# A change to a kernel

A Trainium2 kernel in raw Bass. Each change is traced through the code before it is run; then its result is given, and at the end why.

## The inputs

From the reference program:

~~~python
kernel_name = 'mk_macaron_d1_jaxref_r4_24a286'
~~~

The reference program's inputs, by name, type and shape:

~~~text
L0_attn_x: float32 [2, 2048, 256]
L0_attn_Wq: float32 [256, 256]
L0_attn_bq: float32 [256]
L0_attn_Wk: float32 [256, 256]
L0_attn_bk: float32 [256]
L0_attn_Wv: float32 [256, 256]
L0_attn_bv: float32 [256]
L0_attn_Wo: float32 [256, 256]
L0_attn_bo: float32 [256]
L0_ffn_gate_w: float32 [16, 256]
L0_ffn_Wg: float32 [16, 512, 256]
L0_ffn_Wu: float32 [16, 512, 256]
L0_ffn_Wd: float32 [16, 256, 512]
L0_ffn_Ws_g: float32 [512, 256]
L0_ffn_Ws_u: float32 [512, 256]
L0_ffn_Ws_d: float32 [256, 512]
~~~

## The kernel

This version passes the check below. Parts that the changes do not touch are left out, as marked.

~~~python
from contextlib import ExitStack
import numpy as np
B, S, D = 2, 2048, 256
N = B * S
P = 128
NT = N // P
TPB = S // P
NQ = NT // 4
E, F = 16, 512
CAP = S * 2 // E
H, HD = 16, 16
VW = HD + 1
DC = D // P
FC = F // P
# ... lines 15 to 33 left out
class Signal:
# ... lines 35 to 39 left out
    def done(self, ins):
        self.part(ins, self.by)
    def bump(self, eng):
        eng.sem_inc(self.sem, self.by)
        self.total += self.by
    def at(self, n):
        return self.sem, self.base + int(n * self.by)
    def wait(self, eng, n):
        if n > 0:
            eng.wait_ge(*self.at(n))
class Steps:
    def __init__(self, sem, names):
        self.sem, self.names, self.K = sem, names, len(names)
        self.at = {n: k for k, n in enumerate(names)}
# ... lines 54 to 58 left out
    def wait(self, eng, name, i, d=0):
        v = self.value(name, i, d)
        if isinstance(v, int) and v <= 0:
            return
        eng.wait_ge(self.sem, v)
    def done(self, ins, name):
        assert self.names[self.next] == name, (self.names[self.next], name)
        self.next = (self.next + 1) % self.K
        ins.then_inc(self.sem, 1)
    def skip(self, eng, i, names):
        first = self.at[names[0]]
        v = i * self.K + first
        if v > 0:
            eng.wait_ge(self.sem, v)
# ... lines 73 to 75 left out
        eng.sem_inc(self.sem, len(names))
def passes(eng, n, body, tail=1):
    body(0)
    if n > tail + 1:
        with eng.Fori(1, n - tail) as i:
# ... lines 81 to 83 left out
class Program:
# ... lines 85 to 103 left out
        at = self.nc.sbuf_base + -self.nc.sbuf_base % 32
# ... lines 105 to 108 left out
    def settle(self, eng):
        eng.sem_inc(self.settled, 1)
# ... lines 111 to 121 left out
    def load_stack(self, eng, dst, a, b, head, sem):
        tab, ds = self.head_rows(a, b), self.bass.ds
        for lo, n in ((0, 2 * HD), (2 * HD, HD)) if a == 0 else ((0, HD), (HD, 2 * HD)):
            eng.dma_start(dst[lo:lo + n, :].bitcast(self.f32), tab[0:n, ds(head - b * H, 1), :]).then_inc(sem, 16)
# ... lines 126 to 129 left out
    def load_constants(self, st):
# ... lines 131 to 158 left out
        with self.scope() as t, nc.Block() as blk:
# ... lines 160 to 175 left out
            def _(dve):
# ... lines 177 to 191 left out
                dve.tensor_tensor(self.gate[:, :, at + E:at + 2 * E], gate[:, :, :], self.gate[:, :, at:at + E].bitcast(self.f32),
                                  ALU.subtract).then_inc(s_cast, 1)
                dve.wait_ge(s_cast, 3)
    def ffn(self, x, out, first=0, ready=0, lead=False):
        nc, ALU, ACT, AX, bass = self.nc, self.ALU, self.ACT, self.AX, self.bass
        f32, f32r, bf16 = self.f32, self.f32r, self.bf16
        J, NI, W = NQ, NQ + E, 4 * P
        KN = 6
        with self.scope() as t, nc.Block() as blk:
            KB = 1024
# ... lines 202 to 205 left out
            raw = [t.sb("raw_g", [P, DC, F]), t.sb("raw_u", [P, DC, F])]
            columns_at = [region(f"columns{h}", 32 * KB) for h in range(2)]
            raw.append(t.sb("raw_d", [P, FC, D]))
            assert nc.sbuf_base == base + XQ_AT
            hidden_at = region("hidden", 32 * KB)
            weights_at.append(region("weights1", 24 * KB))
            XT = [columns_at[h]("XT", [P, J, DC, W], f32r) for h in range(2)]
            wts = [weights_at[k]("wts", [P, 6, DC * F], f32r) for k in range(2)]
            xn_all = weights_at[0]("xn", [P, KN, 4, D], f32)
            hT = [hidden_at(f"hT{h}", [P, 2, FC, W], f32r, 16 * KB * h) for h in range(2)]
            xq_all = hidden_at("xq", [P, J, 4, D], f32)
            gl, hf = t.sb("gl", [P, 2, W]), t.sb("hf", [P, 2, W])
            eo = t.sb("eo", [P, 2, 4, D])
            xr = t.sb("xr", [P, 2, 4, ROW])
            wt = t.sb("wt", [P, 2, 4])
            scores = t.sb("scores", [P, 4, B, 4, E])
            rows = t.sb("rows", [P, 4, P])
            idx = t.sb("idx", [P, E, B, CAP // P], self.i32)
            st6, mv = t.sb("st6", [P, 2, 4, 6]), t.sb("mv", [P, 2, 4, 2])
            std, rstd, shift = (t.sb(n_, [P, 2, 4]) for n_ in ("std", "rstd", "shift"))
            mx = t.sb("mx", [P, NT])
            cand, either, drop = (t.sb(n_, [P, 1], self.i32) for n_ in ("cand", "either", "drop"))
            ge, cnt = t.sb("ge", [P, 4 * P], bf16), t.sb("cnt", [P, 1])
            pGU = t.ps("pGU", [P, 4, W])
            pD = t.ps("pD", [P, 2, 2, D])
            pX, pC = t.ps("pX", [P, W]), t.ps("pC", [P, W])
            spare = xr[:, :, :, :].rearrange("p k q w -> p k (q w)")
            lg, dif, ex = (spare[:, k, o:o + NT * E].rearrange("p (t e) -> p t e", e=E)
                           for k, o in ((0, 0), (0, NT * E), (1, 0)))
            lgT = spare[:, 1, NT * E:NT * E + W]
            pL = lambda b: pD[:, b, :, :].rearrange("p r d -> p (r d)")
            by_tile = lambda b: (pX, pC)[b][:, :].rearrange("p (t h e) -> p t e h", h=2, e=E)
            pT = lambda q, c: pGU[:, 2 * (q % 2) + c, :]
            pG, pU = (lambda b: pGU[:, b, :]), (lambda b: pGU[:, 2 + b, :])
            turned = lambda c: (pX, pC)[c][:, :]
            held = lambda q: self.acc[:, 4 * (q % 4):4 * (q % 4) + 4, :]
            ring = lambda q: (q - (ready > 0)) % KN
            kept = [sum(ring(q) == k for q in range(ready, J)) for k in range(KN)]
            def xq(q):
                return held(q) if ready else (self.first_x if q < first else xq_all)[:, q, :, :]
            def xn(q):
                if q < ready:
                    return self.xn_ahead[:, q, :, :] if q < AHEAD else held(q)
                return xn_all[:, ring(q), :, :]
            def weight(k, w, h):
                return wts[k][:, 2 * w + h, :].rearrange("p (c f) -> p c f", c=FC if w == 2 else DC)
            slot = lambda s: 1 if s < J else s % 2
            column = lambda s: s if s < J else s % 2
            sig = self.counter
            s_x = [sig(f"x{q}", 16) for q in range(J)]
            s_raw = [sig(f"raw{w}", 16) for w in range(3)]
            s_stored = [sig(f"stored{k}", 16) for k in range(KN)]
            s_scores = sig("scores_stored", 16 * 4 * B)
            s_res = [sig(f"res{k}", 16) for k in range(2)]
            s_so = [sig(f"shared_out{k}", 16) for k in range(2)]
            s_rows = [sig(f"gathered{k}", 64) for k in range(2)]
            s_sc = [sig(f"scattered{k}", 64) for k in range(2)]
            s_lg, s_lgT = sig("pe_lg"), sig("act_lgT")
            s_LT, s_L, s_turned, s_T, s_G, s_U, s_D, s_tot, s_rpe = (sig("pe_" + n_) for n_ in
                ("LT", "L", "rows", "T", "G", "U", "D", "tot", "route"))
            s_std, s_xn, s_xh, s_ex, s_gelu, s_hh, s_wh = (sig("act_" + n_) for n_ in
                ("std", "xn", "xh", "ex", "gelu", "hh", "wh"))
# ... lines 268 to 274 stand in the diff
            search = {at: n for n, at in enumerate(hooks[:NBITS])}
            TE = TPB * E
            G = P // WQ
            NG = E // G
            FAR, ROUND = 4096.0, float(3 << 22)
            diag = t.sb("diag", [P, B * E])
            thr, need = t.sb("thr", [P, B, E]), t.sb("need", [P, B, E])
            gt, eq, sel = (t.sb(n_, [P, B, TPB, E], bf16) for n_ in ("gt", "eq", "sel"))
            TG = 4
            NTG = TPB // TG
            in_group = t.sb("in_group", [P, B, NTG, E], bf16)
            hi, lo = t.sb("hi", [P, B * TE], bf16), t.sb("lo", [P, B * TE], bf16)
            own = t.sb("own", [P, B, NG, WQ, G])
            found = t.sb("found", [P, B, NG, 2, G])
            best = t.sb("best", [P, 1], self.i32)
            rank, quot = spare[:, 0, 0:B * TE], spare[:, 0, B * TE:2 * B * TE]
            fits = spare[:, 1, 0:B * TE].rearrange("p (b t e) -> p b t e", b=B, e=E)
            mine = spare[:, 1, B * TE:2 * B * TE].rearrange("p (c w g) -> p c w g", w=8, g=G)
            hot_hi = columns_at[0]("hot_hi", [P, TPB * NG, WQ, G], self.f16)
            hot_lo = columns_at[0]("hot_lo", [P, WQ, TE], self.f16, 8 * KB)
            tok = columns_at[1]("tok", [P, WQ, TE], self.f16)
            flat = lambda a_: a_[:, :, :, :].rearrange("p b t e -> p (b t e)")
            by_expert = pC[:, 0:B * E].rearrange("p (b e) -> p b e", e=E)
            p_rank = pC[:, :].rearrange("p (b t e) -> p b t e", b=B, e=E)
            p_tok = pC[:, 0:NG * WQ * G].rearrange("p (n w) -> p n w", n=NG)
            linked = [0]
            by_four = lambda a_: a_.rearrange("p (j t) e -> p j t e", t=4)
            def link(v, m):
                linked[0] += 1
                s_v.done(m)
                s_v.wait(v, linked[0])
            def grouped(v, mask):
                with nc.allow_low_precision(reason="counts up to four"):
                    link(v, v.tensor_reduce(in_group[:, :, :, :].rearrange("p b g e -> p (b g) e"),
                                            mask[:, :, :, :].rearrange("p b (g r) e -> p (b g) e r", r=TG), AX.X, ALU.add))
            def thresholds(v):
                s_go.done(v.tensor_scalar(diag[:, :], self.pick, best[:, :].bitcast(f32), None, ALU.mult))
            def masks(v):
                v.wait_ge(*s_rpe.at(1))
                link(v, v.tensor_copy(thr[:, :, :], by_expert))
                for b in range(B):
                    tb = thr[:, b, :].unsqueeze(1).unsqueeze(1).to_broadcast([P, 4, 4, E])
                    v.tensor_tensor(by_four(gt[:, b, :, :]), scores[:, :, b, :, :], tb, ALU.is_gt)
                    m = v.tensor_tensor(by_four(eq[:, b, :, :]), scores[:, :, b, :, :], tb, ALU.is_equal)
                link(v, m)
                s_go.bump(v)
                grouped(v, eq)
            def needed(v):
                v.wait_ge(*s_rpe.at(2))
                s_go.done(v.tensor_scalar(need[:, :, :], by_expert, -1.0, float(CAP), ALU.mult, ALU.add))
            def select(v):
                v.wait_ge(*s_rpe.at(3))
                for b in range(B):
                    nb = need[:, b, :].unsqueeze(1).to_broadcast([P, TPB, E])
                    m = v.tensor_tensor(fits[:, b, :, :], p_rank[:, b, :, :], nb, ALU.is_le)
                link(v, m)
                link(v, v.tensor_tensor(flat(fits), flat(fits), flat(eq), ALU.mult))
                link(v, v.tensor_tensor(flat(sel), flat(fits), flat(gt), ALU.add))
                grouped(v, sel)
                s_go.bump(v)
            def slots(v):
# ... lines 336 to 339 left out
            def digits(v):
                link(v, v.tensor_scalar(quot, quot, ROUND, None, ALU.add))
                link(v, v.tensor_scalar(quot, quot, ROUND, None, ALU.subtract))
# ... lines 343 to 425 left out
            def split_lo(eng, k, w, by):
                by.done(eng.tensor_tensor(weight(k, w, 1), raw[w][:, :, :], weight(k, w, 0).bitcast(f32), ALU.subtract))
            @blk.sync
            def _(sp):
# ... lines 430 to 448 left out
                for w in range(3):
                    s_wls.wait(sp, w + 1)
# ... lines 451 to 474 left out
                    s_so[k].wait(sp, J // 2 + 1)
            @blk.tensor
            def _(t_):
                def turn_x(q):
                    if q >= ready:
                        t_.wait_ge(*s_xn.at(q - ready + 1))
                    elif q < AHEAD:
                        t_.wait_ge(*self.s_ahead.at(q + 1))
                    else:
                        t_.wait_ge(*self.s_norm.at(q + 1))
                    s_xh.wait(t_, 2 * (q - 1))
                    s_xl.wait(t_, 2 * (q - 1))
                    for j in range(4):
                        for c in range(DC):
                            m = t_.transpose(pT(q, c)[:, j * P:(j + 1) * P], xn(q)[:, j, c * P:(c + 1) * P], self.ident[:, :])
                    s_LT.done(m)
                def logits(q):
                    t_.wait_ge(*s_xl.at(2 * (q + 1)))
                    b, r = q // 4, q % 4
                    for c in range(DC):
                        for h in range(2):
                            m = t_.matmul(pL(b), self.gate[:, c, (3 - r) * 2 * E:(3 - r) * 2 * E + P], XT[h][:, q, c, :],
                                          start=(r, c, h) == (0, 0, 0), stop=(r, c, h) == (3, DC - 1, 1))
                    s_L.done(m)
                def turn_logits(b):
                    t_.wait_ge(*s_lgT.at(b + 1))
                    for j in range(4):
                        m = t_.transpose((pX, pC)[b][:, j * P:(j + 1) * P], lgT[:, j * P:(j + 1) * P], self.ident[:, :])
                    s_lg.done(m)
                def side(s, h):
                    if h == "l":
                        turn_logits(1)
                    if (s, h) in search:
                        s_cnt.wait(t_, search[s, h] + 1)
                        s_tot.done(t_.matmul(pC[:, 0:1], self.same_expert[:, :], cnt[:, :], start=True, stop=True))
                    for step in route_pe.get((s, h), []):
                        step(t_)
                def gu(s, f, hook={}):
                    i = s - 1
                    n, k, col = 4 * i + f, slot(i), column(i)
                    if f == 0:
                        s_xl.wait(t_, 2 * max(i + 1, J))
                        if i < J:
                            t_.wait_ge(*s_wls.at(2))
                        else:
                            s_wl.wait(t_, 3 * (i - J) + 2)
                    for w, (ps, user, by) in enumerate(((pG, s_gelu, s_G), (pU, s_mul, s_U))):
                        user.wait(t_, n - 1)
                        for c in range(DC):
                            cols = slice(f * P, (f + 1) * P)
                            m = self.product3(t_, ps(f % 2), weight(k, w, 0)[:, c, cols], weight(k, w, 1)[:, c, cols],
                                              XT[0][:, col, c, :], XT[1][:, col, c, :], c == 0, c == DC - 1)
                            if c == DC - 1:
                                by.done(m)
                            if (w, c) in hook:
                                side(s, hook[w, c])
                def rows_down(d, q, c, to):
                    k = slot(d)
                    rows_ = slice(q * P, (q + 1) * P)
                    return self.product3(t_, to, hT[0][:, d % 2, c, rows_], hT[1][:, d % 2, c, rows_],
                                         weight(k, 2, 0)[:, c, :], weight(k, 2, 1)[:, c, :], c == 0, c == FC - 1)
# ... lines 536 to 542 stand in the diff
                            s_wl.wait(t_, 3 * (d - J) + 3)
                        if d == 0:
                            t_.wait_ge(*s_soft.at(B))
                    s_ev.wait(t_, 2 * (d - 1) + h + 1)
                    for q in (2 * h, 2 * h + 1):
                        for c in range(FC):
                            m = rows_down(d, q, c, pD[:, q // 2, q % 2, :])
                            if (q, c) == (2 * h + 1, FC - 1):
                                s_D.done(m)
# ... lines 552 to 564 stand in the diff
                        s_Dq.done(m)
                def turn(item, c):
                    if c == 0:
                        s_rows[item % 2].wait(t_, (item - J) // 2 + 1)
                    if item > J:
                        s_xl.wait(t_, 2 * (item - 1) + c + 1)
                    for q in range(4):
                        m = t_.transpose(turned(c)[:, q * P:(q + 1) * P], xr[:, item % 2, q, c * P:(c + 1) * P], self.ident[:, :])
                    s_T.done(m)
                for q in range(J + 2):
                    if q < J:
                        turn_x(q)
                    if q >= 2:
                        logits(q - 2)
                    if q == J - 1:
                        turn_logits(0)
                for s in range(1, J + 1):
                    gu(s, 0, {(0, 1): "a"} if s > 1 else {(0, 0): "l"})
                    gu(s, 1, {(0, 1): "b"} if s > 1 else {})
                    if s == 1:
                        t_.wait_ge(*s_soft.at(B))
                        for j in range(4):
                            m = t_.transpose(pX[:, j * P:(j + 1) * P], scores[:, j, :, :, :].rearrange("p b t e -> p (b t e)"),
                                             self.ident[:, :])
                        s_turned.done(m)
                    if 1 < s < J:
                        down(s, 0, {(0, 1): "c", (1, 3): "d"})
                        down(s, 1, {(3, 2): "e"})
                    gu(s, 2, {(1, 0): "f"} if s > 1 else {(0, 1): "c"})
                    gu(s, 3, {(0, 1): "g"} if s > 1 else {(0, 0): "f", (1, 1): "g"})
                down(J, 0, {(0, 1): "c", (1, 3): "d"})
                down(J, 1, {(3, 2): "e"})
                down(J + 1, 0)
                down(J + 1, 1)
                turn(J, 0)
                turn(J, 1)
                for s in range(J + 1, NI + 2):
                    if s <= NI:
                        gu(s, 0)
                        gu(s, 1)
                    if s < NI:
                        turn(s, 0)
                        turn(s, 1)
                    if s > NI:
                        last_down(NI - 1)
                    elif s > J + 1:
                        down(s, 0)
                        down(s, 1)
                    if s <= NI:
                        gu(s, 2)
                        gu(s, 3)
                if lead:
                    for _ in range(WARM):
                        t_.matmul(pG(0)[:, 0:P], self.ones[:, :], self.ones[:, :],
                                  start=True, stop=True)
            @blk.scalar
            def _(a):
                def deviation(q):
                    n = q - ready
                    a.wait_ge(*s_mv.at(n + 1))
                    s_rstd.wait(a, n - 1)
# ... lines 626 to 655 left out
                def hidden(s, f):
# ... lines 657 to 664 left out
                    s_hh.done(a.activation(hT[0][:, i % 2, f, :], hf[:, f % 2, :], ACT.Copy))
# ... lines 666 to 731 left out
            def _(v):
# ... lines 733 to 737 left out
                    for j in range(4):
                        m = v.bn_stats(st6[:, n % 2, j, :], xq(q)[:, j, :])
                    s_st6.done(m)
                    v.wait_ge(*s_st6.at(n + 1))
                    s_std.wait(v, n - 1)
                    s_shift.wait(v, n - 1)
                    self.settle(v)
                    for j in range(4):
                        m = v.bn_aggr(mv[:, n % 2, j, :], st6[:, n % 2, j, :])
                    s_mv.done(m)
                def scale(q):
                    n = q - ready
                    v.wait_ge(*s_std.at(n + 1))
                    s_xn.wait(v, n - 1)
                    s_rstd.done(v.reciprocal(rstd[:, n % 2, :], std[:, n % 2, :]))
                    v.wait_ge(*s_rstd.at(n + 1))
                    s_shift.done(v.scalar_tensor_tensor(shift[:, n % 2, :], mv[:, n % 2, :, 0], -1.0, rstd[:, n % 2, :],
                                                        ALU.mult, ALU.mult))
                def low_columns(q):
                    for c in range(DC):
                        v.wait_ge(*s_xh.at(2 * q + c + 1))
                        s_xl.done(v.tensor_tensor(XT[1][:, q, c, :], pT(q, c), XT[0][:, q, c, :].bitcast(f32), ALU.subtract))
                def softmax_in(b):
                    ts = slice(b * TPB, (b + 1) * TPB)
                    v.wait_ge(*s_lg.at(b + 1))
                    link(v, v.tensor_reduce(lg[:, ts, :], by_tile(b), AX.X, ALU.add))
                    link(v, v.tensor_reduce(mx[:, ts], lg[:, ts, :], AX.X, ALU.max))
                    s_dif.done(v.tensor_tensor(dif[:, ts, :], lg[:, ts, :], mx[:, ts].unsqueeze(2).to_broadcast([P, TPB, E]),
                                               ALU.subtract))
                def softmax_out(b):
                    ts = slice(b * TPB, (b + 1) * TPB)
                    v.wait_ge(*s_ex.at(b + 1))
                    v.wait_ge(*s_dif.at(b + 1))
                    link(v, v.tensor_reduce(mx[:, ts], ex[:, ts, :], AX.X, ALU.add))
                    link(v, v.reciprocal(mx[:, ts], mx[:, ts]))
                    total = mx[:, ts].rearrange("p (t j) -> p j t", j=4).unsqueeze(3).to_broadcast([P, 4, 4, E])
                    s_soft.done(v.tensor_tensor(scores[:, :, b, :, :], ex[:, ts, :].rearrange("p (t j) e -> p j t e", j=4), total, ALU.mult))
                def decide(n):
                    v.wait_ge(*s_tot.at(n + 1))
                    link(v, v.scalar_tensor_tensor(drop[:, :], pC[:, 0:1], float(CAP), self.powers[:, n:n + 1], ALU.is_lt, ALU.mult))
                    if n == NBITS - 1:
                        link(v, v.tensor_tensor(best[:, :], cand[:, :], drop[:, :], ALU.bitwise_xor))
                    else:
                        link(v, v.tensor_tensor(cand[:, :], either[:, :], drop[:, :], ALU.bitwise_xor))
                def side(s, h):
                    n = search.get((s, h))
                    if n is not None:
                        if n == 0:
                            link(v, v.tensor_copy(cand[:, :], self.bits[:, 0:1]))
                        else:
                            decide(n - 1)
                        s_cnt.done(v.tensor_scalar(ge[:, :], rows[:, :, :].rearrange("p j k -> p (j k)"), cand[:, :].bitcast(f32),
                                                   None, ALU.is_ge, ALU.add, accum_out=cnt[:, :]))
                        if n + 1 < NBITS:
                            link(v, v.tensor_tensor(either[:, :], cand[:, :], self.bits[:, n + 1:n + 2], ALU.bitwise_or))
                    elif hooks.index((s, h)) == NBITS if (s, h) in hooks else False:
                        decide(NBITS - 1)
                    for step in route_dve.get((s, h), []):
                        step(v)
                def mul(s, f):
                    n = 4 * (s - 1) + f
# ... lines 799 to 805 stand in the diff
                    v.wait_ge(*s_hh.at(4 * i + f + 1))
                    s_hl.done(v.tensor_tensor(hT[1][:, i % 2, f, :], hf[:, f % 2, :], hT[0][:, i % 2, f, :].bitcast(f32), ALU.subtract))
                def gathered(item):
                    for c in range(DC):
                        v.wait_ge(*s_xh.at(2 * item + c + 1))
                        s_xl.done(v.tensor_tensor(XT[1][:, column(item), c, :], turned(c),
                                                  XT[0][:, column(item), c, :].bitcast(f32), ALU.subtract))
                def evacuate(s, h):
                    d = s - 2
                    k = d % 2
                    if h == 0:
                        if d < J:
                            v.wait_ge(*s_res[k].at(d // 2 + 1))
                        else:
                            s_so[k].wait(v, J // 2)
                            s_sc[k].wait(v, (d - J) // 2)
                            s_wt.wait(v, d - J + 1)
                    v.wait_ge(*s_D.at(2 * d + h + 1))
                    for r in range(2):
                        q = 2 * h + r
                        if d < J:
                            m = v.scalar_tensor_tensor(eo[:, k, q, :], pD[:, h, r, :], 0.5, eo[:, k, q, :], ALU.mult, ALU.add)
                        else:
                            m = v.tensor_scalar(eo[:, k, q, :], pD[:, h, r, :], wt[:, k, q:q + 1], 0.5, ALU.mult, ALU.mult)
                    s_ev.done(m)
                def evacuate_last(d):
                    k = d % 2
                    s_sc[k].wait(v, (d - J) // 2)
                    s_wt.wait(v, d - J + 1)
                    for q in range(4):
                        v.wait_ge(*s_Dq.at(q + 1))
                        s_evq.done(v.tensor_scalar(eo[:, k, q, :], own_bank(q), wt[:, k, q:q + 1], 0.5,
                                                   ALU.mult, ALU.mult))
                def gate_weights(item):
                    s_ev.wait(v, 2 * (item - 1))
                    col = xr[:, item % 2, :, :].rearrange("p q w -> p w q")[:, D + item - J:D + item - J + 1, :]
                    s_wt.done(v.tensor_copy(wt[:, item % 2, :].unsqueeze(1), col))
                def split(item, w):
                    s_wh.wait(v, 3 * (item - J + 1) + w + 1)
                    split_lo(v, slot(item), w, s_wl)
                if ready:
                    statistics(ready)
                    statistics(ready + 1)
                    scale(ready)
                    low_columns(0)
                    scale(ready + 1)
                    statistics(ready + 2)
                    low_columns(1)
                    scale(ready + 2)
                    for q in range(2, J):
                        low_columns(q)
                    softmax_in(0)
                    for k in range(4):
                        self.s_out[k].wait(v, 2)
                    v.wait_ge(*self.s_table.at(READY))
                else:
                    for q in range(J + 3):
                        if q < J:
                            statistics(q)
                        if q >= 3:
                            low_columns(q - 3)
                        if q < J:
                            scale(q)
                        if q == J + 1:
                            softmax_in(0)
                softmax_out(0)
                softmax_in(1)
                softmax_out(1)
                for s in range(1, J + 1):
                    side(s, "b")
                    mul(s, 0)
                    if s == 1:
                        v.wait_ge(*s_turned.at(1))
                        s_rowed.done(v.tensor_copy(rows[:, :, :], pX[:, :].rearrange("p (j k) -> p j k", k=P)))
                        v.wait_ge(*s_rowed.at(1))
# ... lines 881 to 888 stand in the diff
                    if s > 1:
                        evacuate(s, 0)
                    side(s, "f")
                    if s > 1:
                        evacuate(s, 1)
                    side(s, "g")
# ... lines 895 to 902 stand in the diff
                low(J, 2)
                side(J, "f")
                mul(J, 3)
                side(J + 1, "a")
                low(J, 3)
                evacuate(J, 0)
                evacuate(J, 1)
                evacuate(J + 1, 0)
                gathered(J)
                evacuate(J + 1, 1)
                gate_weights(J)
                for s in range(J + 1, NI + 2):
                    if s < NI:
                        split(s, 0)
                    if s <= NI:
                        mul(s, 0)
                        mul(s, 1)
                        low(s, 0)
                        low(s, 1)
                    if s < NI:
                        gathered(s)
                        split(s, 1)
                    if s > NI:
                        evacuate_last(NI - 1)
                    elif s > J + 1:
                        evacuate(s, 0)
                        evacuate(s, 1)
                    if s < NI:
                        gate_weights(s)
                        split(s, 2)
                    if s <= NI:
                        mul(s, 2)
                        mul(s, 3)
                        low(s, 2)
                        low(s, 3)
                if lead:
                    self.counter("proj_w", 16).wait(v, 2)
                    s_wh.wait(v, 3 * (E + 1) + 1)
                    s_wl.done(v.tensor_tensor(self.lead_w[1][:, :, :], self.qkv_raw[:, :, :], self.lead_w[0][:, :, :].bitcast(f32),
                                              ALU.subtract))
                    self.counter("proj_x_lead0", 16).wait(v, 1)
                    s_mv.wait(v, J)
                    for j in range(4):
                        m = v.bn_stats(st6[:, J % 2, j, :], self.lead_x[0][:, j, :])
                    s_st6.done(m)
                    s_st6.wait(v, J + 1)
                    s_std.wait(v, J)
                    self.settle(v)
                    for j in range(4):
                        m = v.bn_aggr(mv[:, J % 2, j, :], st6[:, J % 2, j, :])
                    s_mv.done(m)
                    s_std.wait(v, J + 1)
                    s_rstd.done(v.reciprocal(self.lead[:, 0, :], std[:, J % 2, :]))
                    s_rstd.wait(v, J + 1)
                    s_shift.done(v.scalar_tensor_tensor(self.lead[:, 1, :], mv[:, J % 2, :, 0], -1.0, self.lead[:, 0, :],
                                                        ALU.mult, ALU.mult))
                    s_shift.wait(v, J + 1)
            @blk.gpsimd
            def _(g):
                def gather(item):
                    k, e = item % 2, item - J
                    if e >= 2:
                        s_T.wait(g, 2 * (e - 1))
                        s_wt.wait(g, e - 1)
                    self.settle(g)
                    rows_ = idx[:, e, :, :].rearrange("p b h -> p (b h)")
                    for q in range(4):
                        s_rows[k].part(g.indirect_dma_start(xr[:, k, q, :], None, self.table[:, :],
                                                            bass.IndirectOffsetOnAxis(rows_[:, q:q + 1], 0)), 16)
                def scatter(item):
                    k, e = item % 2, item - J
                    if e == 0:
                        for n_ in range(2):
                            s_so[n_].wait(g, J // 2)
                    else:
                        s_sc[1 - k].wait(g, (e - 1) // 2 + 1)
                    rows_ = idx[:, e, :, :].rearrange("p b h -> p (b h)")
                    for q in range(4):
                        if item == NI - 1:
                            g.wait_ge(*s_evq.at(q + 1))
                            self.settle(g)
                        elif q % 2 == 0:
                            g.wait_ge(*s_ev.at(2 * item + q // 2 + 1))
                            self.settle(g)
                        sent = g.indirect_dma_start(out, bass.IndirectOffsetOnAxis(rows_[:, q:q + 1], 0), eo[:, k, q, :],
                                                    None, compute_op=ALU.add)
                        if item == NI - 1 and q < 2:
                            s_so[q].done(sent)
                        else:
                            s_sc[k].part(sent, 16)
                def split_shared(w):
                    if ready:
                        s_raw[w].wait(g, 1)
                        s_wh.done(g.tensor_copy(weight(1, w, 0), raw[w][:, :, :]))
                    s_wh.wait(g, w + 1)
                    n = weight(1, w, 0).shape[1] // 2
                    for half in range(2):
                        part = slice(half * n, (half + 1) * n)
                        m = g.tensor_tensor(weight(1, w, 1)[:, part, :], raw[w][:, part, :], weight(1, w, 0)[:, part, :].bitcast(f32),
                                            ALU.subtract)
                    s_wls.done(m)
                for q in range(ready, J):
                    if ready:
                        split_shared(q - ready)
                    g.wait_ge(*s_xn.at(q - ready + 1))
                    if not ready and q >= KN:
                        s_stored[q % KN].wait(g, 1)
                    s_stored[ring(q)].done(g.dma_start(tv[q], xn(q)))
                    if not ready and 3 <= q <= 5:
# ... lines 1012 to 1021 stand in the diff
                            s_stored[k].wait(g, kept[k])
                        gather(J)
                        gather(J + 1)
                for s in range(J + 1, NI + 2):
                    if J + 1 < s + 1 < NI and s > J:
                        gather(s + 1)
                    if s > J + 1:
                        scatter(s - 2)
        for made in self.signals.values():
            made.base = made.total
    def projections(self, st, x):
        nc, ALU, ACT, bass, AX = self.nc, self.ALU, self.ACT, self.bass, self.AX
        f32, f32r, bf16, sig = self.f32, self.f32r, self.bf16, self.counter
        J, W, KS = NQ, 4 * P, ROWS_RING
        with self.scope() as t, nc.Block() as blk:
            w = self.lead_w
            trig = t.sb("trig", [P, 2, S])
            bias = t.sb("bias", [P, 4])
            head_of = t.sb("head_of", [P, 32], bf16)
            xq_ring = t.sb("xq", [P, 2, 4, D])
            xq = lambda q: xq_ring[:, q % 3 - 1, :, :] if q > 1 and q % 3 else self.lead_x[q % 3][:, :, :]
            xn = t.sb("xn", [P, 2, 4, D])
            st6, mv = t.sb("st6", [P, 2, 4, 6]), t.sb("mv", [P, 2, 4, 2])
            std, rstd, shift = (t.sb(n_, [P, 2, 4]) for n_ in ("std", "rstd", "shift"))
            rstd_of = lambda q: rstd[:, q % 2, :] if q else self.lead[:, 0, :]
            shift_of = lambda q: shift[:, q % 2, :] if q else self.lead[:, 1, :]
            xT = [self.sk_at(f"xT{h}", [P, 2, DC, W], f32r, (16 + 8 * h) * 1024) for h in range(2)]
            turn_pair = t.sb("turn_pair", [P, 2, 4, W])
            turn_last = t.sb("turns", [P, 4, W])
            turns = [turn_pair[:, 0, :, :], turn_pair[:, 1, :, :], turn_last[:, :, :]]
            both = self.rows_at("halves", [P, KS, 2, 2, W], f32r)
            half = [both[:, :, h, :, :] for h in range(2)]
            squares = t.sb("squares", [P, 6, W], bf16)
            norm, top = t.sb("norm", [P, J // 2]), t.sb("top", [P, 1])
            best, prod = t.sb("best", [1, 2]), t.sb("prod", [1, 1])
            zero, warm = self.sq_at("zero", [B * H, 512], f32), t.sb("warm", [1, 1])
            pX = t.ps("pX", [P, DC, W])
            pQ = t.ps("pQ", [P, 3, W])
            pV = t.ps("pV", [P, 2, 2, D])
            pN = t.ps("pN", [P, W])
            s_x = [sig(f"proj_x{k}", 16) for k in range(3)]
            s_x1 = sig("proj_x_lead1", 16)
            s_c, s_zero = sig("proj_const", 16), sig("proj_zero", 16)
            s_n0 = sig("proj_act_first")
            s_trig = [sig("proj_trig_first", 16), sig("proj_trig", 16)]
            s_T, s_Q, s_V, s_N, s_tt = (sig("proj_pe_" + n_) for n_ in ("T", "Q", "V", "N", "top"))
            s_std, s_xn, s_xh, s_sq, s_hi, s_ve = (sig("proj_act_" + n_) for n_ in ("std", "xn", "xh", "sq", "hi", "v"))
            s_set, s_st6, s_mv, s_rstd, s_shift, s_xl, s_turn, s_norm, s_top, s_flag = (
                sig("proj_dve_" + n_) for n_ in ("set", "stats", "mv", "rstd", "shift", "xl", "turn", "norm", "top", "flag"))
            s_y, s_lo = (sig("proj_pool_" + n_) for n_ in ("y", "lo"))
            s_last, s_last_y = sig("proj_dve_lo"), sig("proj_dve_y")
            POOL_LOW = 2 * J - 3
            HEAD_AFTER = ((4, 0), (4, 1), (5, 0), (5, 1))
            s_clear = self.s_clear
            xv = x.rearrange("(q t p) d -> q p t d", t=4, p=P)
            @blk.sync
            def _(sp):
                def load(q):
                    s_xn.wait(sp, q - 2)
                    s_x[q % 3].done(sp.dma_start(xq(q), xv[q]))
                def store(n):
# ... lines 1083 to 1239 left out
            def _(v):
# ... lines 1241 to 1263 left out
                def low_columns(q):
                    for c in range(DC):
                        v.wait_ge(*s_xh.at(2 * q + c + 1))
                        s_xl.done(v.tensor_tensor(xT[1][:, q % 2, c, :], pX[:, c, :], xT[0][:, q % 2, c, :].bitcast(f32), ALU.subtract))
# ... lines 1268 to 1301 left out
                def low(n):
                    v.wait_ge(*s_hi.at(n + 1))
                    s_last.done(v.tensor_tensor(half[1][:, n % KS, :, :], turns[n % 3][:, 0:2, :],
                                                half[0][:, n % KS, :, :].bitcast(f32), ALU.subtract))
                k = (2 * J - 1) % 3
                s_turn.wait(v, 4 * J)
                v.tensor_tensor(turns[k][:, 0, :], turns[k][:, 0, :], turns[k][:, 2, :], ALU.subtract)
                s_last_y.done(v.tensor_tensor(turns[k][:, 1, :], turns[k][:, 1, :], turns[k][:, 3, :], ALU.add))
                low(POOL_LOW)
# ... lines 1311 to 1313 left out
                low(POOL_LOW + 1)
# ... lines 1315 to 1320 left out
                low(POOL_LOW + 2)
                v.wait_ge(*s_flag.at(3))
            @blk.gpsimd
            def _(g):
# ... lines 1325 to 1330 left out
                def turned(n):
                    k = n % 3
                    g.wait_ge(*s_turn.at(2 * (n + 1)))
                    g.tensor_tensor(turns[k][:, 0, :], turns[k][:, 0, :], turns[k][:, 2, :], ALU.subtract)
                    s_y.done(g.tensor_tensor(turns[k][:, 1, :], turns[k][:, 1, :], turns[k][:, 3, :], ALU.add))
                def low(n):
                    g.wait_ge(*s_hi.at(n + 1))
                    s_lo.done(g.tensor_tensor(half[1][:, n % KS, :, :], turns[n % 3][:, 0:2, :],
                                              half[0][:, n % KS, :, :].bitcast(f32), ALU.subtract))
                for n in range(2 * J - 1):
                    turned(n)
                    if 1 <= n <= POOL_LOW:
                        low(n - 1)
# ... lines 1344 to 1347 left out
    def exact_shift(self):
# ... lines 1349 to 1351 left out
        with self.scope() as t, nc.Block() as blk:
# ... lines 1353 to 1366 left out
            def guarded(eng, body):
                r = eng.value_load(self.unsafe[0:1, 0:1], min_val=0, max_val=1)
                with eng.If(r > 0):
                    body(eng)
                eng.end_ifs()
            def heads(eng, body):
                for b in range(B):
                    with eng.Fori(b * H, (b + 1) * H) as h:
# ... lines 1375 to 1404 left out
            def _(v):
                def run(v):
                    v.tensor_copy(ident[:, :], self.ident[:, :]).then_inc(s_ident, 1)
                    v.sem_inc(s_go, 1)
                    def head(b, h):
# ... lines 1410 to 1422 left out
                        dve_h.done(v.scalar_tensor_tensor(halves[:, 1, :], pM[:, 0:P], -1.0,
                                                          halves[:, 0, :].bitcast(self.f32), ALU.mult, ALU.subtract), "lo")
# ... lines 1425 to 1459 left out
        at = 64 * (hh % 2) + 3 * HD
# ... lines 1461 to 1463 left out
    def attention(self, x, out):
        nc, ALU, ACT, bass = self.nc, self.ALU, self.ACT, self.bass
        f32, f32r, sig = self.f32, self.f32r, self.counter
# ... lines 1467 to 1472 left out
        with self.scope() as t, nc.Block() as blk:
# ... lines 1474 to 1766 left out
            def _(v):
# ... lines 1768 to 1787 left out
                def split(m, c, part=slice(0, 512), again=0):
# ... lines 1789 to 1798 left out
                    s_yT.done(v.scalar_tensor_tensor(yT[1][:, part], yq[:, part], bias_v[:, c:c + 1], yT[0][:, part].bitcast(f32),
                                                     ALU.add, ALU.subtract))
# ... lines 1801 to 1841 left out
                for n in range(NW):
# ... lines 1843 to 1848 left out
                    if n == 60:
# ... lines 1850 to 1852 left out
                        s_wh.done(v.tensor_tensor(wo[1][:, :, :], raw[:, :, :], wo[0][:, :, :].bitcast(f32), ALU.subtract))
# ... lines 1854 to 1874 left out
        sig = self.counter
# ... lines 1876 to 1943 left out
~~~

## The check

Each version is built for the chip and then run in the instruction-level simulator with its race detector on. The run must end, and the outputs must be finite and agree with the reference within bounds. A version can fail by a data race, a semaphore race, a deadlock, NaN or inf, wrong values, a read of memory that it has not written, or a refusal by the build. The simulator fills memory that was never written with NaN and refuses most reads of bytes that still belong to an earlier tile. The race detector takes semaphore waits and drains, with what follows from them, as order. Queue order serves between TensorE's matmuls and transposes, except in the row-tile case below; on another engine it does not order a compute instruction's write after an earlier compute instruction's read, whatever the distance. It also counts as data races, when nothing orders them, two engines on one PSUM bank and 32-partition quadrant, reads included; two matmuls from different row tiles of one tiling mode into one bank and quadrant; and two Pool instructions in which different Q7 cores both read or both write the same 16 partitions, the cores being counted from each operand's start partition. A wait on an engine's compute instruction covers its earlier compute instructions. Most reads of SBUF or PSUM bytes last written under another tensor's name are refused, padding included.

## Change 1, to the kernel above

~~~diff
--- before.py
+++ after.py
@@ -268,7 +268,13 @@
             s_st6, s_mv, s_rstd, s_shift, s_xl, s_soft, s_rowed, s_mul, s_hl, s_ev, s_wl, s_wt, s_dif, s_cnt, s_v, s_go, s_hot, s_idx = (
                 sig("dve_" + n_) for n_ in ("stats", "mv", "rstd", "shift", "xl", "soft", "rows", "mul", "hl", "ev", "wl", "wt",
                                             "dif", "cnt", "route", "go", "hot", "idx"))
-            s_wls = sig("pool_wl")
+            s_wls, s_hlp = sig("pool_wl"), sig("pool_hl")
+            POOL_LOWS = 4 * (J - 1) + 2
+            def low_made(eng, n):
+                if n <= POOL_LOWS:
+                    s_hlp.wait(eng, n)
+                else:
+                    s_hl.wait(eng, n - POOL_LOWS)
             s_Dq, s_evq = sig("pe_last_D"), sig("dve_last_ev")
             own_bank = lambda q: (pD[:, 0, 0, :], pX[:, 0:D], pD[:, 1, 0, :], pC[:, 0:D])[q]
             hooks = [(1, h) for h in "cfg"] + [(s, h) for s in range(2, J + 1) for h in "abcdefg"]
@@ -536,7 +542,7 @@
                 def down(s, h, hook={}):
                     d = s - 2
                     if h == 0:
-                        t_.wait_ge(*s_hl.at(4 * (d + 1)))
+                        low_made(t_, 4 * (d + 1))
                         if d < J:
                             t_.wait_ge(*s_wls.at(3))
                         else:
@@ -552,13 +558,13 @@
                             if (q, c) in hook:
                                 side(s, hook[q, c])
                 def last_down(d):
-                    t_.wait_ge(*s_hl.at(4 * d + FC - 1))
+                    low_made(t_, 4 * d + FC - 1)
                     s_wl.wait(t_, 3 * (d - J) + 3)
                     s_ev.wait(t_, 2 * d)
                     for q in range(2):
                         for c in range(FC - 1):
                             rows_down(d, q, c, own_bank(q))
-                    t_.wait_ge(*s_hl.at(4 * (d + 1)))
+                    low_made(t_, 4 * (d + 1))
                     for q in range(4):
                         for c in range(FC - 1 if q < 2 else 0, FC):
                             m = rows_down(d, q, c, own_bank(q))
@@ -799,7 +805,7 @@
                     v.wait_ge(*s_gelu.at(n + 1))
                     v.wait_ge(*s_U.at(n + 1))
                     s_hh.wait(v, n - 1)
-                    s_hl.wait(v, n - 1)
+                    low_made(v, n - 1)
                     s_mul.done(v.tensor_tensor(hf[:, f % 2, :], gl[:, f % 2, :], pU(f % 2), ALU.mult))
                 def low(s, f):
                     i = s - 1
@@ -881,8 +887,6 @@
                     side(s, "c")
                     mul(s, 1)
                     side(s, "d")
-                    low(s, 0)
-                    low(s, 1)
                     side(s, "e")
                     if s == J:
                         break
@@ -895,8 +899,6 @@
                     mul(s, 2)
                     side(s + 1, "a")
                     mul(s, 3)
-                    low(s, 2)
-                    low(s, 3)
                     if s <= 3:
                         split(J, s - 1)
                 mul(J, 2)
@@ -1012,10 +1014,22 @@
                         split_shared(q - 3)
                 if ready:
                     g.wait_ge(*self.s_table.at(READY))
+                def low(n):
+                    s, f = n // 4 + 1, n % 4
+                    g.wait_ge(*s_hh.at(n + 1))
+                    s_hlp.done(g.tensor_tensor(hT[1][:, (s - 1) % 2, f, :], hf[:, f % 2, :],
+                                               hT[0][:, (s - 1) % 2, f, :].bitcast(f32), ALU.subtract))
+                for n in range(6):
+                    low(n)
                 for d in range(J):
+                    if 0 < d < J - 2:
+                        for n in range(4 * d + 2, 4 * d + 6):
+                            low(n)
                     g.wait_ge(*s_ev.at(2 * (d + 1)))
                     s_so[d % 2].done(g.dma_start(ov[d], eo[:, d % 2, :, :]))
                     if d == J - 3:
+                        for n in range(4 * d + 6, 4 * d + 10):
+                            low(n)
                         g.wait_ge(*s_idx.at(1))
                         g.wait_ge(*s_scores.at(1))
                         for k in range(KN):
~~~

### Trace

1. The hunks, in order. J = NQ = 8, NI = 24, FC = 4.
- Signals: adds `s_hlp = sig("pool_hl")`, `POOL_LOWS = 4*7+2 = 30`, and `low_made`, which waits on `s_hlp` for n <= 30 and otherwise on `s_hl` at n - 30.
- PE `down` and `last_down`: the `s_hl` waits become `low_made`.
- DVE `mul`: the WAR wait on `hf` becomes `low_made(v, n - 1)`.
- DVE loop over s: `low(s,0)`, `low(s,1)`, `low(s,2)`, `low(s,3)` are removed; `low(J,2)` and `low(J,3)` after the loop stay.
- Pool: adds `low(n)`, which writes `hT[1][:, i%2, f]` from `hf` and `hT[0]`; it is issued around the stores of `eo`.

2. Does every low get made exactly once? On DVE the removed ones are s=1..8 with f=0,1 (16) and s=1..7 with f=2,3 (14; s=8 breaks earlier), so 30, being n=0..29. On Pool, `range(6)` gives 0..5. Then `0 < d < J - 2` is d=1..5: d=1 gives 6..9, d=2 gives 10..13, d=3 gives 14..17, d=4 gives 18..21, d=5 gives 22..25. After the store at d=5, `range(4*d+6, 4*d+10)` gives 26..29. That totals 30, equal to POOL_LOWS. DVE keeps n=30, 31 and then 32..95, so `s_hl` reaches 2 + 64 = 66.

3. Values at the waits. `down(2)` has d=0 and waits s_hlp 4. `down(J)` has d=6 and waits s_hlp 28. `down(J+1)` has d=7 and asks for 32, so it waits s_hl 2. `last_down(23)` asks for 95 and 96, so s_hl 65 and 66. The final total is exactly 66, so none is out of reach. Values of 0 and -1 (mul n=1 and n=0) are dropped by `if n > 0`.

4. Suspicion: `down` with d=7 reads hT[1][:,1,0:2], made by Pool as n=28 and 29, yet waits only on DVE's s_hl 2. The second increment is `low(J,3)`. Before it DVE runs `mul(J,3)`, n=31, which calls `low_made(v, 30)` and so waits s_hlp 30. DVE thus knows that Pool's thirty lows are complete before its own low n=31, and PE inherits that order. `mul(J,3)` closes the mixed case.

5. `hf` has two slots. Pool low(n) reads `hf[:, n%2]`; the next writer is mul(n+2), which waits `low_made(n+1)`, the count that includes index n. First: mul 2 waits s_hlp 1. Middle: mul 16 waits 15. Switch: mul 30 waits s_hlp 29 (index 28), mul 31 waits 30 (index 29), mul 32 waits s_hl 1 (index 30), mul 33 waits s_hl 2. All cover the reader. For the read after write, low(n) waits `s_hh.at(n+1)`, whose instruction is `a.activation(hT[0][:, i % 2, f, :], hf[:, f % 2, :], ACT.Copy)`. That copy reads the same `hf`, so a correct ACT already stands behind `s_mul`; ACT's wait lines are left out.

6. `hT[1]` has two item slots. Pool low of item i overwrites what `down` of item i-2 read. With i=2, n=8: DVE's mul(3,0) comes after `evacuate(2, 1)`, which waits `s_D` of d=0; ACT's copy follows that mul, s_hh 9 follows the copy, and Pool low(8) follows s_hh 9. With i=6, n=24: mul(7,0) follows `evacuate(6,1)`, d=4. In the other direction, ACT overwrites `hT[0]` of item i for item i+2 while Pool might still be reading it. mul of item i+2 follows `evacuate` of d=i, whose `down` waited `low_made(4*(i+1))`. Pool's reads are inside that count, or reached by step 4 for i=7. The order does not rest on Pool's queue.

7. `hidden_at` holds both `xq` and the two `hT`, so Pool's first write of `hT1` lands on old `xq` bytes. s_hh 1 comes from ACT after all its normalisations; mul 0 puts DVE's `bn_stats` reads ahead, and the loads were waited on for those reads. The writes carry the same tensor `hT[1]` that PE reads, so no foreign name is read. In the call with `ready`, Pool first passes `self.s_table.at(READY)`, which DVE also passes before its main loop.

8. Can the queues lock? Pool at block d=s-2 runs 4s-6..4s-3 and then waits s_ev 2(s-1), from `evacuate(s,1)`.
- s=2: Pool runs low 0..5. low 4 and 5 need mul(2,0) and mul(2,1), which ask only for s_hlp 3 and 4. PE `down(2)` needs 4. `evacuate(2)` follows, then Pool stores d=0.
- s=3: Pool low 6, 7 need mul(2,2), mul(2,3), which wait s_hlp 5 and 6, already made. mul(3,0) waits 7 and mul(3,1) waits 8, both made before Pool stops at s_ev 4. `down(3)` needs 8.
- s=7: Pool low 22..25, then s_ev 12. `down(7)` waits 24 and mul(7,1), n=25, waits 24.
No edge goes backwards here.

9. The last block: after the d=5 store, low 26..29 precede `s_idx`. mul(7,2) and mul(7,3) wait 25 and 26; mul(8,0) and mul(8,1) wait 27 and 28. PE's s=8 trip has no `down` between `gu(8,1)` and `gu(8,2)`, and `down(J)` wants 28. Once 30 is reached, Pool may sit at `s_idx`: mul(J,2) wants 29, mul(J,3) wants 30, and `down(J+1)` wants DVE's own s_hl. The line that raises `s_idx` is left out, but nothing DVE needs from the lows remains behind Pool. `evacuate(J+1)` reuses eo[1] after the d=5 store, which Pool issued before those lows.

10. Do removed waits uncover anything? Each removed low carried only `s_hh.at(n+1)`. mul still waits `s_gelu`, `s_U` and s_hh n-1, and s_U covers PE's reads of `XT` for that column. `split(J, w)` has its own `s_wh.wait`. The route steps are partly left out; those shown wait on `s_rpe`, `s_tot` or `link`.

11. Legality: `g.tensor_tensor` has operands in SBUF only, so the Trainium skill's rule that GpSimd cannot touch PSUM is met (`hf` and `hT` are not PSUM). f32 minus a bitcast f32r into an f32r output is already used by `split_shared`. All three operands are [P, 512] from partition 0, so each Q7 core keeps its own 16 partitions. No SBUF is added, and there is one more semaphore, raised by Pool alone and rebased by `made.base = made.total`; the total number cannot be formed from what is printed.

12. Weighing: no fault was met. The riskiest new access is PE's read of Pool's n=28 and 29 behind a DVE semaphore, closed by `low_made(v, n - 1)` in `mul(J,3)`. What remains open is whether a left-out ACT or SP line still waits on the old `s_hl` counts. The forecast is a pass.

Verdict before the run: it passes the check (chance of passing: 84 in 100).

### Result

The version passed the check. It also gave the right result on a Trainium2 chip.

## Why change 1 passed

A near version failed with a data race:

~~~text
RaceCondition: Single-core race (core 0)
READ(114_eo) without proper synchronization with prior op WRITE(114_eo) that updates 49_res0 to 64, but this READ only waited on 49_res0 >= 48. Both are SDMA packets (numbered per (queue, engine) ring, over the whole run, in the order their producers registered them): prior is packets on HWDGE queue of SP (qSPDynamicHW) engines 0,1,2,3,4,5,6,7,8,9,10,11,12,13,14,15 (#36 on engine 0); current is packets on SWDGE queue 0 (qPoolDynamic) engines 0,1,2,3,4,5,6,7,8,9,10,11,12,13,14,15 (#22 on engine 0): different DMA queues, and nothing but a waited semaphore orders packets across queues. Remedy: wa [cut]
[cut]
~~~

From that version to this one:

~~~diff
--- before.py
+++ after.py
@@ -1023,9 +1023,12 @@
                     low(n)
                 for d in range(J):
-                    if d < J - 2:
+                    if 0 < d < J - 2:
+                        for n in range(4 * d + 2, 4 * d + 6):
+                            low(n)
+                    g.wait_ge(*s_ev.at(2 * (d + 1)))
+                    s_so[d % 2].done(g.dma_start(ov[d], eo[:, d % 2, :, :]))
+                    if d == J - 3:
                         for n in range(4 * d + 6, 4 * d + 10):
                             low(n)
-                    s_so[d % 2].done(g.dma_start(ov[d], eo[:, d % 2, :, :]))
-                    if d == J - 3:
                         g.wait_ge(*s_idx.at(1))
                         g.wait_ge(*s_scores.at(1))
~~~

The fragile place is Pool's store loop, because the new `low(n)` calls share it with the stores of `eo`. The passing version keeps `g.wait_ge(*s_ev.at(2 * (d + 1)))` directly before every `g.dma_start(ov[d], ...)`. It puts the last four lows, n=26 to 29, behind the d=5 store.

The near version had no `s_ev` wait there. For d=0 to 5 its lows ran first. The last one, n=4d+9, waits for ACT's copy of `mul(d+3, 1)`, which DVE issues after `evacuate(d+2, 1)`, the evacuation of d. That gave an indirect order. For d=6 and 7 no low ran, so nothing printed made Pool wait for the evacuation.

The message fits d=6: slot 0 is loaded for d=0, 2, 4 and 6, so the fourth load brings `49_res0` to 64, while Pool's read knew only 48. The pair is likely that load and the d=6 store; the message gives no value of d. In the passing version the d=6 store waits `s_ev` 14, and `evacuate` had waited `s_res`.

The rule is in the message: only a waited semaphore orders packets across DMA queues. The Trainium skill's DMA page likewise gives completion semaphores as the ordering.

The trace in hindsight. The forecast was right. Steps 4 to 6 decided it for `hf` and `hT`: each overwrite follows its reader through `low_made`, `s_hh` or `s_D`. The trace used the `s_ev` wait only as a deadlock edge in step 8 and never named it as the guard of the store's read of `eo`, the line whose absence broke the near version. Steps 5, 6 and 7 leaned on ACT's left-out wait lines, and step 9 on the left-out raise of `s_idx`. The pass settles step 12's open doubt: no left-out line waits on old `s_hl` counts in a way that hangs or races here.

To carry over. When compute is added to a queue that also issues stores, check every trip, the last ones above all, for a wait that covers the producer of the stored bytes. An order borrowed from the added work ends where that work ends.
